# FFN stage prologue: the second half of batch 0's value mixing moved into the first slot, across the scalar and vector engines, with a later wait for the zero fills

A Trainium2 kernel in raw Bass, reviewed for correctness before it was run.

## The reference

~~~python
import numpy as np
import jax
import jax.numpy as jnp
def _softmax(x, axis=-1):
    return jax.nn.softmax(x, axis=axis)
def _gelu(x):
    return jax.nn.gelu(x, approximate=True)
def _silu(x):
    return jax.nn.silu(x)
def _sigmoid(x):
    return jax.nn.sigmoid(x)
def _layernorm(x, axis=-1, eps=1e-05):
    m = jnp.mean(x, axis=axis, keepdims=True)
    v = jnp.var(x, axis=axis, keepdims=True)
    return (x - m) / jnp.sqrt(v + eps)
def _scatter_add(tgt, idx, src, axis=0):
    return tgt.at[idx].add(src)
def _segment_sum(src, seg, n):
    return jax.ops.segment_sum(src, seg, n)
kernel_name = 'mk_flamingo_gated_d2_seqx_r4_4ac92a'
def setup_inputs(seed: int=0):
    np.random.seed(seed)
    _w = jnp.asarray
    def _rec_inputs():
        import jax
        import jax.numpy as jnp
        _rk = jax.random.key(seed)
        x = -0.0002928 + 1 * jax.random.normal(jax.random.fold_in(_rk, 1), (8, 256, 256), jnp.float32)
        _lenS = 256 - jax.random.randint(jax.random.fold_in(_rk, 7), (8,), 0, max(1, 256 // 4) + 1, jnp.int32)
        _lenS2 = 120 - jax.random.randint(jax.random.fold_in(_rk, 8), (8,), 0, max(1, 120 // 4) + 1, jnp.int32)
        _ctx_1024P = jax.random.normal(jax.random.fold_in(_rk, 11), (8, 16, 256), jnp.float32)
        _ctx_1024c = jax.random.dirichlet(jax.random.fold_in(_rk, 511), 0.3 * jnp.ones((16,), jnp.float32), (8, 120))
        _ctx_1024t = jnp.einsum('bsk,bkd->bsd', _ctx_1024c, _ctx_1024P)
        _ctx_1024t = _ctx_1024t * jax.lax.rsqrt(jnp.mean(jnp.square(_ctx_1024t)) + 1e-12) * 0.953939
        ctx_1024 = -1.39393e-06 + 0.999914 * (_ctx_1024t + 0.3 * jax.random.normal(jax.random.fold_in(_rk, 611), (8, 120, 256), jnp.float32))
        _validS = jnp.arange(256)[None, :] < _lenS[:, None]
        _validS2 = jnp.arange(120)[None, :] < _lenS2[:, None]
        _causal = jnp.tril(jnp.ones((256, 256), dtype=bool))
        mask_Bx1xS2_bk0 = jnp.logical_not(jnp.broadcast_to(_validS2[:, None, :], (8, 1, 120)))
        mask_SxS2_fk0 = jnp.where(jnp.broadcast_to(_validS2[0:1, :], (256, 120)), -1000000000.0, 0.0).astype(jnp.float32)
        mask_BxS2_bf0 = jnp.logical_not(jnp.ones((8, 120), dtype=bool))
        _g = jax.random.normal(jax.random.fold_in(_rk, 9001), (2, 2), jnp.float32)
        _g = jnp.sign(_g) * jnp.maximum(jnp.abs(_g), 1.0) + (_g == 0) * 1.0
        g_xattn = _g[0]
        g_ffn = _g[1]
        return (x, ctx_1024, mask_Bx1xS2_bk0, mask_SxS2_fk0, mask_BxS2_bf0, g_xattn, g_ffn)
    x, ctx_1024, mask_Bx1xS2_bk0, mask_SxS2_fk0, mask_BxS2_bf0, g_xattn, g_ffn = _rec_inputs()
    def _L0_xattn_setup():
        import jax, jax.numpy as jnp
        import numpy as np
        D_MODEL = 256
        NUM_HEADS = 16
        D_K = D_MODEL // NUM_HEADS
        SCALE = float(np.sqrt(D_K))
        key = jax.random.key(seed)
        ks = jax.random.split(key, 12)
        B, Lq, Lk = (2, 512, 512)
        inp = {'query': jax.random.normal(ks[0], (B, Lq, D_MODEL), jnp.float32), 'key': jax.random.normal(ks[1], (B, Lk, D_MODEL), jnp.float32), 'value': jax.random.normal(ks[2], (B, Lk, D_MODEL), jnp.float32), 'mask': jax.random.randint(ks[3], (B, 1, Lk), 0, 2).astype(bool), 'Wq': jax.random.normal(ks[4], (D_MODEL, D_MODEL), jnp.float32) * 0.02, 'bq': jnp.zeros((D_MODEL,), jnp.float32), 'Wk': jax.random.normal(ks[5], (D_MODEL, D_MODEL), jnp.float32) * 0.02, 'bk': jnp.zeros((D_MODEL,), jnp.float32), 'Wv': jax.random.normal(ks[6], (D_MODEL, D_MODEL), jnp.float32) * 0.02, 'bv': jnp.zeros((D_MODEL,), jnp.float32), 'Wo': jax.random.normal(ks[7], (D_MODEL, D_MODEL), jnp.float32) * 0.02, 'bo': jnp.zeros((D_MODEL,), jnp.float32)}
        return inp
    _L0_xattn_all = _L0_xattn_setup()
    _L0_xattn_in = {k: v for k, v in _L0_xattn_all.items() if k in ('Wq', 'bq', 'Wk', 'bk', 'Wv', 'bv', 'Wo', 'bo')}
    del _L0_xattn_all
    def _L0_ffn_setup():
        import jax, jax.numpy as jnp
        import numpy as np
        B, T, DIM = (2, 512, 256)
        H, DH, E, K = (16, 64, 8, 2)
        key = jax.random.key(seed)
        ks = jax.random.split(key, 7)
        s = 0.02
        return {'x': jax.random.normal(ks[0], (B, T, DIM), jnp.float32), 'Wq': jax.random.normal(ks[1], (H, DH, DIM), jnp.float32) * s, 'Wk': jax.random.normal(ks[2], (H, DH, DIM), jnp.float32) * s, 'Wv': jax.random.normal(ks[3], (E, DH, DIM), jnp.float32) * s, 'Ws': jax.random.normal(ks[4], (H, E, DIM), jnp.float32) * s, 'Wd': jax.random.normal(ks[5], (H, E, DIM), jnp.float32) * s, 'Wo': jax.random.normal(ks[6], (E, DIM, DH), jnp.float32) * s}
    _L0_ffn_all = _L0_ffn_setup()
    _L0_ffn_in = {k: v for k, v in _L0_ffn_all.items() if k in ('Wq', 'Wk', 'Wv', 'Ws', 'Wd', 'Wo')}
    del _L0_ffn_all
    def _L1_xattn_setup():
        import jax, jax.numpy as jnp
        import numpy as np
        B, S, E, H = (2, 512, 256, 16)
        D = E // H
        NEG = -1000000000.0
        key = jax.random.key(seed)
        ks = jax.random.split(key, 12)
        def xavier(k, shape):
            fan_in, fan_out = (shape[1], shape[0])
            lim = jnp.sqrt(6.0 / (fan_in + fan_out))
            return jax.random.uniform(k, shape, jnp.float32, -lim, lim)
        inp = {'Q_input': jax.random.normal(ks[0], (B, S, E), jnp.float32), 'K_input': jax.random.normal(ks[1], (B, S, E), jnp.float32), 'V_input': jax.random.normal(ks[2], (B, S, E), jnp.float32), 'causal_mask': jnp.where(jnp.tril(jnp.ones((S, S), bool)), 0.0, NEG).astype(jnp.float32), 'padding_mask': jnp.zeros((B, S), bool), 'W_q': xavier(ks[3], (E, E)), 'b_q': jnp.zeros((E,), jnp.float32), 'W_k': xavier(ks[4], (E, E)), 'b_k': jnp.zeros((E,), jnp.float32), 'W_v': xavier(ks[5], (E, E)), 'b_v': jnp.zeros((E,), jnp.float32), 'W_o': xavier(ks[6], (E, E)), 'b_o': jnp.zeros((E,), jnp.float32)}
        return inp
    _L1_xattn_all = _L1_xattn_setup()
    _L1_xattn_in = {k: v for k, v in _L1_xattn_all.items() if k in ('W_q', 'b_q', 'W_k', 'b_k', 'W_v', 'b_v', 'W_o', 'b_o')}
    del _L1_xattn_all
    def _L1_ffn_setup():
        import jax, jax.numpy as jnp
        import numpy as np
        D = 256
        H = 1024
        E = 12
        K = 3
        B, S = (1, 512)
        key = jax.random.key(seed)
        ks = jax.random.split(key, 6)
        scale = 0.02
        x = jax.random.normal(ks[0], (B, S, D), dtype=jnp.float32)
        Wg = jax.random.normal(ks[1], (D, E), dtype=jnp.float32) * scale
        Wup = jax.random.normal(ks[2], (E, D, H), dtype=jnp.float32) * scale
        bup = jax.random.normal(ks[3], (E, H), dtype=jnp.float32) * scale
        Wdown = jax.random.normal(ks[4], (E, H, D), dtype=jnp.float32) * scale
        bdown = jax.random.normal(ks[5], (E, D), dtype=jnp.float32) * scale
        return {'x': x, 'Wg': Wg, 'Wup': Wup, 'bup': bup, 'Wdown': Wdown, 'bdown': bdown}
    _L1_ffn_all = _L1_ffn_setup()
    _L1_ffn_in = {k: v for k, v in _L1_ffn_all.items() if k in ('Wg', 'Wup', 'bup', 'Wdown', 'bdown')}
    del _L1_ffn_all
    return {'x': x, 'ctx_1024': ctx_1024, 'mask_Bx1xS2_bk0': mask_Bx1xS2_bk0, 'mask_SxS2_fk0': mask_SxS2_fk0, 'mask_BxS2_bf0': mask_BxS2_bf0, 'g_xattn': g_xattn, 'g_ffn': g_ffn, 'L0_xattn_Wq': _L0_xattn_in['Wq'], 'L0_xattn_bq': _L0_xattn_in['bq'], 'L0_xattn_Wk': _L0_xattn_in['Wk'], 'L0_xattn_bk': _L0_xattn_in['bk'], 'L0_xattn_Wv': _L0_xattn_in['Wv'], 'L0_xattn_bv': _L0_xattn_in['bv'], 'L0_xattn_Wo': _L0_xattn_in['Wo'], 'L0_xattn_bo': _L0_xattn_in['bo'], 'L0_ffn_Wq': _L0_ffn_in['Wq'], 'L0_ffn_Wk': _L0_ffn_in['Wk'], 'L0_ffn_Wv': _L0_ffn_in['Wv'], 'L0_ffn_Ws': _L0_ffn_in['Ws'], 'L0_ffn_Wd': _L0_ffn_in['Wd'], 'L0_ffn_Wo': _L0_ffn_in['Wo'], 'L1_xattn_W_q': _L1_xattn_in['W_q'], 'L1_xattn_b_q': _L1_xattn_in['b_q'], 'L1_xattn_W_k': _L1_xattn_in['W_k'], 'L1_xattn_b_k': _L1_xattn_in['b_k'], 'L1_xattn_W_v': _L1_xattn_in['W_v'], 'L1_xattn_b_v': _L1_xattn_in['b_v'], 'L1_xattn_W_o': _L1_xattn_in['W_o'], 'L1_xattn_b_o': _L1_xattn_in['b_o'], 'L1_ffn_Wg': _L1_ffn_in['Wg'], 'L1_ffn_Wup': _L1_ffn_in['Wup'], 'L1_ffn_bup': _L1_ffn_in['bup'], 'L1_ffn_Wdown': _L1_ffn_in['Wdown'], 'L1_ffn_bdown': _L1_ffn_in['bdown']}
def reference(x, ctx_1024, mask_Bx1xS2_bk0, mask_SxS2_fk0, mask_BxS2_bf0, g_xattn, g_ffn, L0_xattn_Wq, L0_xattn_bq, L0_xattn_Wk, L0_xattn_bk, L0_xattn_Wv, L0_xattn_bv, L0_xattn_Wo, L0_xattn_bo, L0_ffn_Wq, L0_ffn_Wk, L0_ffn_Wv, L0_ffn_Ws, L0_ffn_Wd, L0_ffn_Wo, L1_xattn_W_q, L1_xattn_b_q, L1_xattn_W_k, L1_xattn_b_k, L1_xattn_W_v, L1_xattn_b_v, L1_xattn_W_o, L1_xattn_b_o, L1_ffn_Wg, L1_ffn_Wup, L1_ffn_bup, L1_ffn_Wdown, L1_ffn_bdown):
    import jax
    import jax.numpy as jnp
    def _L0_xattn_ref(query, key, value, mask, Wq, bq, Wk, bk, Wv, bv, Wo, bo):
        import jax, jax.numpy as jnp
        import numpy as np
        D_MODEL = 256
        NUM_HEADS = 16
        D_K = D_MODEL // NUM_HEADS
        SCALE = float(np.sqrt(D_K))
        B, Lq, _ = query.shape
        Lk = key.shape[1]
        Q = (query @ Wq + bq).reshape(B, Lq, NUM_HEADS, D_K).transpose(0, 2, 1, 3)
        K = (key @ Wk + bk).reshape(B, Lk, NUM_HEADS, D_K).transpose(0, 2, 1, 3)
        V = (value @ Wv + bv).reshape(B, Lk, NUM_HEADS, D_K).transpose(0, 2, 1, 3)
        scores = jnp.einsum('bhqd,bhkd->bhqk', Q, K) / SCALE
        m = mask[:, None, :, :]
        scores = jnp.where(m, -jnp.inf, scores)
        fully_masked = jnp.all(m, axis=-1, keepdims=True)
        scores = jnp.where(fully_masked, 0.0, scores)
        attn = jax.nn.softmax(scores, axis=-1)
        attn = jnp.where(fully_masked, 0.0, attn)
        out = jnp.einsum('bhqk,bhkd->bhqd', attn, V)
        out = out.transpose(0, 2, 1, 3).reshape(B, Lq, D_MODEL)
        return out @ Wo + bo
    def _L0_ffn_ref(x, Wq, Wk, Wv, Ws, Wd, Wo):
        import jax, jax.numpy as jnp
        import numpy as np
        B, T, DIM = (2, 512, 256)
        H, DH, E, K = (16, 64, 8, 2)
        scale = DH ** (-0.5)
        q = jnp.einsum('btc,hdc->bhtd', x, Wq)
        k = jnp.einsum('btc,hdc->bhtd', x, Wk)
        gate_v = jnp.einsum('btc,hec->bthe', x, Ws)
        w, sel = jax.lax.top_k(gate_v, K)
        wsig = jax.nn.sigmoid(w)
        oh = jax.nn.one_hot(sel, E, dtype=x.dtype)
        mix_v = jnp.einsum('bthk,bthke->bthe', wsig, oh)
        proj_v = jnp.einsum('btc,edc->bted', x, Wv)
        v = jnp.einsum('bthe,bted->bhtd', mix_v, proj_v)
        scores = jnp.einsum('bhid,bhjd->bhij', q * scale, k)
        probs = jax.nn.softmax(scores, axis=-1)
        attn = jnp.einsum('bhij,bhjd->bihd', probs, v)
        gate_o = jnp.einsum('btc,hec->bthe', x, Wd)
        _, sel_o = jax.lax.top_k(gate_o, K)
        mask_o = jax.nn.one_hot(sel_o, E, dtype=x.dtype).sum(axis=3)
        res = jnp.einsum('bthe,bthd,efd->bthf', mask_o, attn, Wo)
        return res.sum(axis=2)
    def _L1_xattn_ref(Q_input, K_input, V_input, causal_mask, padding_mask, W_q, b_q, W_k, b_k, W_v, b_v, W_o, b_o):
        import jax, jax.numpy as jnp
        import numpy as np
        B, S, E, H = (2, 512, 256, 16)
        D = E // H
        NEG = -1000000000.0
        b = Q_input.shape[0]
        def proj(x, W, bias):
            y = x @ W.T + bias
            return y.reshape(b, -1, H, D).transpose(0, 2, 1, 3)
        Q = proj(Q_input, W_q, b_q)
        K = proj(K_input, W_k, b_k)
        V = proj(V_input, W_v, b_v)
        scale = 1.0 / jnp.sqrt(jnp.float32(D))
        scores = jnp.einsum('bhqd,bhkd->bhqk', Q, K) * scale
        scores = jnp.where(padding_mask[:, None, None, :], NEG, scores)
        scores = scores + causal_mask
        attn = jax.nn.softmax(scores, axis=-1)
        ctx = jnp.einsum('bhqk,bhkd->bhqd', attn, V)
        ctx = ctx.transpose(0, 2, 1, 3).reshape(b, -1, E)
        return ctx @ W_o.T + b_o
    def _L1_ffn_ref(x, Wg, Wup, bup, Wdown, bdown):
        import jax, jax.numpy as jnp
        import numpy as np
        D = 256
        H = 1024
        E = 12
        K = 3
        B, S = (1, 512)
        gate_logits = jnp.einsum('bsd,de->bse', x, Wg)
        topw, sel = jax.lax.top_k(gate_logits, K)
        topw = jax.nn.softmax(topw.astype(jnp.float32), axis=-1).astype(x.dtype)
        cw = jnp.einsum('bsk,bske->bse', topw, jax.nn.one_hot(sel, E, dtype=x.dtype))
        h = jax.nn.gelu(jnp.einsum('bsd,edh->ebsh', x, Wup) + bup[:, None, None, :], approximate=False)
        y = jnp.einsum('ebsh,ehd->ebsd', h, Wdown) + bdown[:, None, None, :]
        return jnp.einsum('bse,ebsd->bsd', cw, y)
    x = x + jnp.tanh(g_xattn[0]) * _L0_xattn_ref(_layernorm(x, axis=-1), ctx_1024, ctx_1024, mask_Bx1xS2_bk0, L0_xattn_Wq, L0_xattn_bq, L0_xattn_Wk, L0_xattn_bk, L0_xattn_Wv, L0_xattn_bv, L0_xattn_Wo, L0_xattn_bo)
    x = x + jnp.tanh(g_ffn[0]) * _L0_ffn_ref(_layernorm(x, axis=-1), L0_ffn_Wq, L0_ffn_Wk, L0_ffn_Wv, L0_ffn_Ws, L0_ffn_Wd, L0_ffn_Wo)
    x = x + jnp.tanh(g_xattn[1]) * _L1_xattn_ref(_layernorm(x, axis=-1), ctx_1024, ctx_1024, mask_SxS2_fk0, mask_BxS2_bf0, L1_xattn_W_q, L1_xattn_b_q, L1_xattn_W_k, L1_xattn_b_k, L1_xattn_W_v, L1_xattn_b_v, L1_xattn_W_o, L1_xattn_b_o)
    x = x + jnp.tanh(g_ffn[1]) * _L1_ffn_ref(_layernorm(x, axis=-1), L1_ffn_Wg, L1_ffn_Wup, L1_ffn_bup, L1_ffn_Wdown, L1_ffn_bdown)
    return x
_drawn_inputs = setup_inputs
def setup_inputs(seed=0):
    import zlib
    import numpy as np
    out = dict(_drawn_inputs(seed))
    spreads = {'g_ffn': (-1.0, 0.6),
     'L0_xattn_bq': (0.0, 0.8),
     'L0_xattn_bk': (0.0, 2.0),
     'L0_xattn_bv': (0.0, 0.387),
     'L0_xattn_bo': (0.0, 0.1),
     'L1_xattn_b_q': (0.0, 0.355),
     'L1_xattn_b_k': (0.0, 2.0),
     'L1_xattn_b_v': (0.0, 0.1),
     'L1_xattn_b_o': (0.0, 0.1)}
    factors = {'L0_xattn_Wq': 8.0,
     'L0_xattn_Wk': 8.0,
     'L0_ffn_Wq': 8.0,
     'L0_ffn_Wk': 8.0,
     'L0_ffn_Wv': 3.109,
     'L0_ffn_Ws': 5.699,
     'L0_ffn_Wd': 5.109,
     'L0_ffn_Wo': 2.88,
     'L1_ffn_bup': 32.891,
     'L1_ffn_bdown': 7.813}
    for name, (base, spread) in spreads.items():
        noise = np.random.default_rng([zlib.crc32(name.encode()), seed]).standard_normal(out[name].shape)
        drawn = base * np.exp(spread * noise) if base else spread * noise
        out[name] = jnp.asarray(drawn.astype(out[name].dtype))
    for name, factor in factors.items():
        out[name] = (out[name] * factor).astype(out[name].dtype)
    return out
~~~

## The kernel before

This version passed the check below.

Parts that the change does not touch are left out, as marked.

~~~python
from contextlib import ExitStack
import numpy as np
import concourse.bass as bass
from concourse import mybir
from concourse.alu_op_type import AluOpType as ALU
ACT = mybir.ActivationFunctionType
AX_X = mybir.AxisListType.X
F32 = mybir.dt.float32
F16 = mybir.dt.float16
I32 = mybir.dt.int32
U8 = mybir.dt.uint8
P = 128
SPLIT = 64.0
UNSPLIT = 1.0 / SPLIT ** 2
NEG = -1.0e9
MASKED = -1.0e30
EPS = 1e-5
RSQRT_SEED = float(0x5F3759DF)
NEWTON_STEPS = 3
B, SQ, D = 8, 256, 256
SK = 120
H = 16
DK = D // H
DH = 64
# ... lines 25 to 27 left out
TILES = B * SQ // P
TPB = SQ // P
C = D // P
# ... lines 31 to 71 left out
SMALL_LOADS = 13
SETUP_BANKS = 4
STRAIGHT_AFTER = 11
def setup_stage(nc, a, s):
    with ExitStack() as ctx:
        sb = lambda name, shape, dt=F32: ctx.enter_context(nc.sbuf_tensor(name, shape, dt))
        sem = lambda name: ctx.enter_context(nc.semaphore(name))
# ... lines 79 to 88 left out
        ps = ctx.enter_context(nc.psum_tensor("setup_psum", [P, SETUP_BANKS + 1, 512], F32))
# ... lines 90 to 213 left out
def run_slots(eng, slot, drains):
# ... lines 215 to 221 left out
    for k in range(drains):
        slot(B + k, B // 2 + k // 2, k % 2)
def within(b, lo, hi=B):
    return not isinstance(b, int) or lo <= b < hi
def has_next(b):
    return within(b, 0, B - 1)
XN_T, CTX_T, Q_T, K_T, V_ = range(5)
XA_FRONT = 5
XA_FRONT_CREDIT = 1
XA_ACT = (XN_T, CTX_T, Q_T, K_T)
XA_LAG = 3
XA_UNITS = 8
HG = 4
BACK = 2 * TPB
def xattn_stage(nc, a, s, layer):
    t = f"x{layer}_"
    w = (s.w0, s.w1)[layer]
    with ExitStack() as ctx:
        sb = lambda name, shape, dt=F32: ctx.enter_context(nc.sbuf_tensor(t + name, shape, dt))
        sem = lambda name: ctx.enter_context(nc.semaphore(t + name))
# ... lines 242 to 265 left out
        ps = ctx.enter_context(nc.psum_tensor(t + "ps", [P, 8, 512], F32))
        front, back = ps[:, 0, :], ps[:, 1, :]
        S = lambda u: ps[:, 2 + u % 2, 0:HG * SK].rearrange("p (h k) -> p h k", h=HG)
        PT = lambda u: ps[0:SK, 4 + u % 2, :].rearrange("p (h q) -> p h q", h=HG)
        O = lambda ti: ps[:, 6 + ti, 0:H * (DK + 1)].rearrange("p (h d) -> p h d", h=H)
# ... lines 271 to 293 left out
        def earlier(b, par, u, lag, do):
            if u >= lag and within(b, 0):
                do(b, par, u - lag)
            elif u < lag and within(b, 1, B + 1):
                do(b - 1, 1 - par, u - lag + XA_UNITS)
        @block.sync
# ... lines 300 to 325 left out
        def _(act):
# ... lines 327 to 366 left out
            def slot(b, half, par):
                for u in range(XA_UNITS):
                    earlier(b, par, u, XA_LAG - 1, pt_part)
                    if has_next(b) and u - 1 in XA_ACT:
                        evacuate(b + 1, 1 - par, u - 1)
                    if within(b, 1, B + 1):
                        if u == 0:
                            back_hi(b - 1, 0)
                        if u == 4:
                            back_hi(b - 1, 1)
                    if within(b, 0):
                        exps(b, u)
                    if has_next(b) and u in (5, 6):
                        spread_keys(b + 1, 1 - par, u - 5)
            run_slots(act, slot, 1)
        @block.tensor
        def _(pe):
# ... lines 384 to 448 left out
            def slot(b, half, par):
                for u in range(XA_UNITS):
                    earlier(b, par, u, 1, transposes)
                    if within(b, 0) and u + 2 < XA_UNITS:
                        score(b, par, u + 2)
                    elif has_next(b) and u + 2 >= XA_UNITS:
                        score(b + 1, 1 - par, u + 2 - XA_UNITS)
                    earlier(b, par, u, XA_LAG, times_v)
                    if has_next(b) and u < XA_FRONT:
                        project(b + 1, half + par, 1 - par, u)
                    if within(b, 1, B + 1):
                        if u == 0:
                            back_product(b - 1, 0)
                        if u == 3:
                            back_transposes(b - 1, 1)
                        if u == 4:
                            back_product(b - 1, 1)
                    if u == 7 and within(b, 0):
                        back_transposes(b, 0)
            run_slots(pe, slot, 1)
        @block.vector
        def _(dve):
# ... lines 471 to 552 left out
                                         s.x[:, bass.ds(TPB * b + ti, 1), :], ALU.mult, ALU.add).then_inc(back_done, 1)
                dve.wait_ge(back_done, BACK + j + 1)
                chain(dve.tensor_tensor(s.xs[:], s.xs[:], s.bo[:, layer, :], ALU.add))
                chain(keep_tile(dve, chain, s, TPB * b + ti))
            chain = Chain(dve, front_step)
            normalised_x(0, 0)
            masks(0, 0, chain)
            find_live(0, chain)
            for j in range(XA_FRONT):
                evacuate(0, 0, j, chain)
            def slot(b, half, par):
                front_chain = Chain(dve, front_step, XA_FRONT_LINKS[layer], b + 1)
                core_chain = Chain(dve, core_step, XA_UNITS, b)
                last_chain = Chain(dve, back_step, 2 * XA_BACK_LINKS[layer], b - 1)
                for u in range(XA_UNITS):
                    if within(b, 0):
                        soft(b, par, u, core_chain)
                    if u == 0 and has_next(b):
                        normalised_x(b + 1, 1 - par)
                        masks(half + par, 1 - par, front_chain)
                    earlier(b, par, u, XA_LAG - 1, pt_part)
                    if has_next(b) and 1 <= u <= XA_FRONT:
                        evacuate(b + 1, 1 - par, u - 1, front_chain)
                    if within(b, 1, B + 1):
                        if u == 0:
                            back_lo(b - 1, 0)
                        if u == 1:
                            last_chain.n = XA_NORM_LINKS[layer]
                            update(b - 1, 0, last_chain)
                        if u == 3:
                            normalise(b - 1, 1 - par, 1, last_chain)
                        if u == 4:
                            back_lo(b - 1, 1)
                        if u == 5:
                            update(b - 1, 1, last_chain)
                            last_chain.close()
                    if u == 7 and within(b, 0):
                        normalise(b, par, 0, Chain(dve, back_step, 2 * XA_BACK_LINKS[layer], b))
                if has_next(b):
                    find_live(1 - par, front_chain)
                    front_chain.close()
            run_slots(dve, slot, 1)
            rsqrt_all(dve, Chain(dve, s.stage_step[layer]), s)
XA_FRONT_LINKS = (8, 8)
XA_BACK_LINKS = (7, 6)
XA_NORM_LINKS = (2, 1)
LAG = 2
F_XN, F_GATES, F_V, F_Q, F_K = 0, 1, 2, 4, 8
FF_FRONT = 12
FF_LAG = 3
FF_FRONT_CREDIT = 1
PARTS = TPB * E0
RING_PARTS = 4
Z_STEPS = {h: range(2 * (h - 4), 2 * (h - 4) + 2) for h in range(4, 8)}
V_STEPS = {h: range(3 * (h - 8), 3 * (h - 8) + 3) for h in range(8, 12)} | {12: range(12, 16)}
Z_STEPS |= {13: range(8, 10), 14: range(10, 13), 15: range(13, 16)}
GATES = 2 * H
def v_number(slot, n):
    if isinstance(slot, int) and slot <= 0:
        return PARTS * (slot + 1) + n
    return 2 * PARTS * slot + E0 + n
def z_number(slot, n):
    if isinstance(slot, int) and slot >= B - 1:
        return 2 * PARTS * (B - 1) + PARTS * (slot - B + 1) + n
    return 2 * PARTS * slot + n + (PARTS if n >= E0 else 0)
def ffn_stage(nc, a, s):
    t = "f_"
    with ExitStack() as ctx:
        sb = lambda name, shape, dt=F32: ctx.enter_context(nc.sbuf_tensor(t + name, shape, dt))
        sem = lambda name: ctx.enter_context(nc.semaphore(t + name))
        two = lambda name, shape, dt=F32: [sb(f"{name}{i}", shape, dt) for i in range(2)]
        xn = two("xn", [P, TPB, D])
        xt = two("xt", [P, 2, C, SQ], F16)
        qt = two("qt", [P, 2, H // 2, SQ], F16)
        kz = [sb(f"kz{i}", [P, 2, H, SQ], F16) for i in range(2)]
        g = sb("g", [P, TPB * GATES, E0])
        work, hit = sb("work", [P, TPB * GATES, E0]), sb("hit", [P, TPB * GATES, E0])
        sel = two("sel", [P, TPB, 2, H, E0])
        top = sb("top", [P, 3, TPB * GATES])
        mix = sb("mix", [P, TPB, H, E0])
        pv = sb("pv", [P, TPB, E0, DH])
        parts = [sb(f"part{i}", [P, H, DH]) for i in range(RING_PARTS)]
        vf = sb("vf", [P, H, DH])
        vh = two("vh", [P, 2, TPB, H, DH + 1], F16)
        mx, nb = two("mx", [P, TPB]), two("nb", [P, TPB])
        pr = two("pr", [P, TPB, SQ])
        pt = two("pt", [P, 2, TPB, TPB, P], F16)
        rs = two("rs", [P, 2 * TPB])
        at = two("at", [P, TPB, H, DH])
        selz = sb("selz", [P, TPB, H, E0])
        z = sb("z", [P, TPB, E0, DH])
        zt = sb("zt", [P, TPB, 2, E0 // 2, P], F16)
        ps = ctx.enter_context(nc.psum_tensor(t + "ps", [P, 8, 512], F32))
        front, back = ps[:, 0, :], ps[:, 1, :]
        S = lambda h: ps[:, 2 + h % 2, :].rearrange("p (t k) -> p t k", t=TPB)
        PT = lambda h: ps[:, 4 + h % 2, :]
        O = lambda h: ps[:, 6 + (h // 2) % 2, 0:4 * (DH + 1)].rearrange("p (h t d) -> p h t d", h=2, t=TPB)
        xn_ready = sem("xn_ready")
        front_ready = sem("front_ready")
        act_front = sem("act_front")
        front_done = sem("front_done")
        gates_ready = sem("gates_ready")
        selz_ready = sem("selz_ready")
        part_ready = sem("part_ready")
        part_used = sem("part_used")
        v_sum = sem("v_sum")
        v_hi = sem("v_hi")
        v_done = sem("v_done")
        at_ready = sem("at_ready")
        z_ready = sem("z_ready")
        s_ready = sem("s_ready")
        s_max = sem("s_max")
        p_ready = sem("p_ready")
# ... lines 666 to 672 left out
        back_done = sem("back_done")
        zeroed = sem("zeroed")
        front_step, core_step, norm_step, back_step = (
            sem("front_step"), sem("core_step"), sem("norm_step"), sem("back_step"))
        block = ctx.enter_context(nc.Block())
        def earlier(b, par, h, lag, do):
            if h >= lag and within(b, 0):
                do(b, par, h - lag)
            elif h < lag and within(b, 1, B + 1):
                do(b - 1, 1 - par, h - lag + H)
        @block.gpsimd
        def _(pool):
            chain = Chain(pool, zeroed)
            for par in range(2):
                chain(pool.memset(vh[par][:, 0, :, :, DH:DH + 1], 1.0))
                chain(pool.memset(vh[par][:, 1, :, :, DH:DH + 1], 0.0))
                chain(pool.memset(kz[par][:].rearrange("p l h k -> p (l h k)").bitcast(F32), 0.0))
            def v_part(slot, n):
                number = v_number(slot, n)
                pool.wait_ge(part_used, number + 1)
# ... lines 693 to 704 left out
            projected(0)
            for n in range(PARTS):
                v_part(-1, n)
            def slot(b, half, par):
                if within(b, 1, B + 1):
                    pool.wait_ge(selz_ready, b)
                    pool.wait_ge(at_ready, b)
                    for n in range(E0):
                        z_part(b, 1 - par, n)
                if has_next(b):
                    projected(b + 1)
                    for n in range(PARTS):
                        v_part(b, n)
                if within(b, 1, B + 1):
                    for n in range(E0, PARTS):
                        z_part(b, 1 - par, n)
            run_slots(pool, slot, 1)
        @block.scalar
        def _(act):
            act.sem_inc(p_ready, 2)
            def pt_part(b, par, h):
                act.wait_ge(pt_ready, 2 + H * b + h + 1)
                act.wait_ge(pv_done, H * b + h + 1)
                act.activation(pt[h % 2][:, 0].rearrange("p c t q -> p (c t q)"), PT(h), ACT.Copy,
                               scale=SPLIT).then_inc(pt_hi, 1)
            def evacuate(b, par, j):
                act.wait_ge(front_ready, FF_FRONT * b + j + 1)
                if j == F_XN:
                    ins = act.activation(xt[par][:, 0].rearrange("p c q -> p (c q)"), front, ACT.Copy, scale=SPLIT)
                elif j == F_GATES:
                    act.activation(g[:].rearrange("p a e -> p (a e)"), front, ACT.Copy, scale=UNSPLIT)
                    ins = act.activation(mix[:], front.rearrange("p (t v h e) -> p t v h e", t=TPB, v=2, h=H)[:, :, 0],
                                         ACT.Exp, scale=-UNSPLIT)
                elif j < F_Q:
                    ins = act.activation(pv[:, j - F_V].rearrange("p e d -> p (e d)"), front, ACT.Copy, scale=UNSPLIT)
                elif j < F_K:
                    r = j - F_Q
                    ins = act.activation(qt[par][:, 0, 2 * r:2 * r + 2, :].rearrange("p m q -> p (m q)"), front,
                                         ACT.Copy, scale=1.0 / SPLIT)
                else:
                    r = j - F_K
                    for odd in range(2):
                        rows = slice(DH * odd, DH * odd + DH)
                        ins = act.activation(kz[par][rows, 0, 4 * r + odd:4 * r + 4:2, :],
                                             front[rows, :].rearrange("p (m k) -> p m k", m=2), ACT.Copy, scale=1.0 / SPLIT)
                ins.then_inc(act_front, 1)
            def v_part(b, par, ti):
                act.wait_ge(v_sum, TPB * b + ti + 1)
                act.activation(vh[par][:, 0, ti, :, 0:DH], vf[:], ACT.Copy).then_inc(v_hi, 1)
            def exps(b, h):
                n = H * b + h
                act.wait_ge(s_max, n + 1)
                act.wait_ge(pt_ready, n + 1)
                for ti in range(TPB):
                    ins = act.activation(pr[h % 2][:, ti, :], S(h)[:, ti, :], ACT.Exp, bias=nb[h % 2][:, ti:ti + 1],
                                         scale=UNSPLIT / DH ** 0.5)
                ins.then_inc(p_ready, 1)
            def back_hi(b, ti):
                act.wait_ge(back_ready, BACK * b + 2 * ti + 1)
                act.wait_ge(back_done, BACK * b + 2 * ti + 2)
                act.activation(zt[:, ti, 0].rearrange("p c q -> p (c q)"), back, ACT.Copy).then_inc(act_back, 1)
            act.wait_ge(zeroed, 6)
            for j in range(FF_FRONT):
                evacuate(0, 0, j)
            for ti in range(TPB):
                v_part(0, 0, ti)
            def slot(b, half, par):
                for h in range(H):
                    earlier(b, par, h, FF_LAG - 1, pt_part)
                    if has_next(b):
                        if 0 <= h - 1 < FF_FRONT:
                            evacuate(b + 1, 1 - par, h - 1)
                        for ti in range(TPB):
                            if h == V_SUMMED[ti] + 1:
                                v_part(b + 1, 1 - par, ti)
                    if h == 1 and within(b, 2, B + 2):
                        back_hi(b - 2, 1)
                    if h == 9 and within(b, 1, B + 1):
                        back_hi(b - 1, 0)
                    if within(b, 0):
                        exps(b, h)
            run_slots(act, slot, 2)
        @block.tensor
        def _(pe):
            pe.sem_inc(pt_ready, 2)
            pe.sem_inc(pv_done, 2)
            pair = lambda ap, c, lo, n: tuple(ap[:, hl, c, lo:lo + n] for hl in range(2))
            def score(b, par, h):
                if h == 0:
                    pe.wait_ge(front_done, FF_FRONT_CREDIT + FF_FRONT * (b + 1))
                pe.wait_ge(p_ready, H * b + h + 1)
                for ti in range(TPB):
                    last = matmul3(pe, S(h)[:, ti, :],
                                   [(pair(qt[par], h // 2, ti * P, P), pair(kz[par], h, 0, SQ))])
                last.then_inc(s_ready, 1)
            def transposes(b, par, h):
                n = H * b + h
                pe.wait_ge(p_ready, 2 + n + 1)
                pe.wait_ge(pt_done, n + 1)
                for c in range(TPB):
                    for ti in range(TPB):
                        at_ = (c * TPB + ti) * P
                        last = pe.transpose(PT(h)[:, at_:at_ + P], pr[h % 2][:, ti, c * P:(c + 1) * P], s.ident[:])
                last.then_inc(pt_ready, 1)
            def times_v(b, par, h):
                if h == 0:
                    pe.wait_ge(v_done, TPB * (b + 1))
                if h % 2 == 0:
                    pe.wait_ge(o_done, H // 2 * b + h // 2 + 1)
                pe.wait_ge(pt_done, 2 + H * b + h + 1)
                for ti in range(TPB):
                    last = matmul3(pe, O(h)[:, h % 2, ti, :],
                                   [(tuple(pt[h % 2][:, hl, c, ti, :] for hl in range(2)),
                                     tuple(vh[par][:, hl, c, h, :] for hl in range(2))) for c in range(TPB)])
                last.then_inc(pv_done, 1)
            def project(b, par, j):
                pe.wait_ge(front_done, FF_FRONT * b + j + 1)
                if j == F_XN:
                    pe.wait_ge(xn_ready, b + 1)
                    for c in range(C):
                        for ti in range(TPB):
                            last = pe.transpose(front[:, c * SQ + ti * P:c * SQ + (ti + 1) * P],
                                                xn[par][:, ti, c * P:(c + 1) * P], s.ident[:])
                elif j == F_GATES:
                    for ti in range(TPB):
# ... lines 830 to 834 left out
                else:
                    w, r = (s.fq, j - F_Q) if j < F_K else (s.fk, j - F_K)
                    for m in range(2):
                        last = matmul3(pe, front[:, m * SQ:(m + 1) * SQ],
# ... lines 839 to 856 left out
            def slot(b, half, par):
                for h in range(H):
                    earlier(b, par, h, 1, transposes)
                    earlier(b, par, h, FF_LAG, times_v)
                    if has_next(b) and h < FF_FRONT:
                        project(b + 1, 1 - par, h)
                    if within(b, 0) and h + 2 < H:
                        score(b, par, h + 2)
                    elif has_next(b) and h + 2 >= H:
                        score(b + 1, 1 - par, h + 2 - H)
                    if within(b, 2, B + 2):
                        if h == 0:
                            back_transposes(b - 2, 1)
                        if h == 1:
                            back_product(b - 2, 1)
                    if within(b, 1, B + 1):
                        if h == 8:
                            back_transposes(b - 1, 0)
# ... lines 875 to 878 left out
        def _(dve):
# ... lines 880 to 904 left out
            def evacuate(b, par, j):
# ... lines 906 to 909 left out
                if j == F_XN:
                    ins = dve.scalar_tensor_tensor(xt[par][:, 1].rearrange("p c q -> p (c q)"), front, SPLIT,
                                                   xt[par][:, 0].rearrange("p c q -> p (c q)"), ALU.mult, ALU.subtract)
                elif j < F_K:
                    m = slice(2 * (j - F_Q), 2 * (j - F_Q) + 2)
                    ins = dve.scalar_tensor_tensor(qt[par][:, 1, m, :].rearrange("p m q -> p (m q)"), front, 1.0 / SPLIT,
                                                   qt[par][:, 0, m, :].rearrange("p m q -> p (m q)"), ALU.mult, ALU.subtract)
                else:
                    for odd in range(2):
                        rows = slice(DH * odd, DH * odd + DH)
                        hs = slice(4 * (j - F_K) + odd, 4 * (j - F_K) + 4, 2)
                        ins = dve.scalar_tensor_tensor(kz[par][rows, 1, hs, :],
                                                       front[rows, :].rearrange("p (m k) -> p m k", m=2),
                                                       1.0 / SPLIT, kz[par][rows, 0, hs, :], ALU.mult, ALU.subtract)
                ins.then_inc(front_done, 1)
            def normalised_x(b, par):
# ... lines 926 to 929 left out
                ins.then_inc(xn_ready, 1)
            def v_part(slot, n):
                ti, e, number = n // E0, n % E0, v_number(slot, n)
                if e == 0:
# ... lines 934 to 944 left out
                if e == E0 - 1:
                    dve.sem_inc(v_sum, 1)
            def v_lo(b, par, ti):
                dve.wait_ge(v_hi, TPB * b + ti + 1)
                dve.tensor_tensor(vh[par][:, 1, ti, :, 0:DH], vf[:], vh[par][:, 0, ti, :, 0:DH],
                                  ALU.subtract).then_inc(v_done, 1)
            def z_part(slot, n):
                ti, e, number = n // E0, n % E0, z_number(slot, n)
                dve.wait_ge(part_ready, number + 1)
                dve.tensor_reduce(z[:, ti, e, :], parts[n % RING_PARTS][:].rearrange("p h d -> p d h"), AX_X,
                                  ALU.add).then_inc(part_used, 1)
                if e == E0 - 1:
                    dve.wait_ge(part_used, RING_PARTS + number + 1)
                    dve.sem_inc(z_ready, 1)
            def maxima(b, h, chain):
                dve.wait_ge(s_ready, H * b + h + 1)
                dve.wait_ge(p_ready, H * b + h + 1)
                chain(dve.tensor_reduce(mx[h % 2][:], S(h), AX_X, ALU.max))
                dve.tensor_scalar(nb[h % 2][:], mx[h % 2][:], -UNSPLIT / DH ** 0.5, None, ALU.mult).then_inc(s_max, 1)
            def pt_part(b, par, h):
                dve.wait_ge(pt_hi, H * b + h + 1)
                dve.scalar_tensor_tensor(pt[h % 2][:, 1].rearrange("p c t q -> p (c t q)"), PT(h), SPLIT,
                                         pt[h % 2][:, 0].rearrange("p c t q -> p (c t q)"),
                                         ALU.mult, ALU.subtract).then_inc(pt_done, 1)
            def normalise(b, par, hp):
                chain = Chain(dve, norm_step, 1, H // 2 * b + hp)
                h = 2 * hp
                dve.wait_ge(pv_done, 2 + H * b + h + 2)
                r = rs[hp % 2][:].rearrange("p (h t) -> p h t", h=2)
                chain(dve.reciprocal(r, O(h)[:, :, :, DH]))
                for ti in range(TPB):
                    ins = dve.tensor_tensor(at[par][:, ti, h:h + 2, :], O(h)[:, :, ti, 0:DH], bcast(r[:, :, ti], DH), ALU.mult)
                ins.then_inc(o_done, 1)
            def back_lo(b, ti):
                dve.wait_ge(act_back, TPB * b + ti + 1)
                dve.tensor_tensor(zt[:, ti, 1].rearrange("p c q -> p (c q)"), back,
                                  zt[:, ti, 0].rearrange("p c q -> p (c q)"), ALU.subtract).then_inc(back_done, 1)
            def update(b, ti):
                chain = Chain(dve, back_step, UPDATE_LINKS, TPB * b + ti)
                j = BACK * b + 2 * ti + 1
                dve.wait_ge(back_ready, j + 1)
                dve.scalar_tensor_tensor(s.xs[:].unsqueeze(1), back[:, 0:D].unsqueeze(1), s.tgu[:, 2:3],
                                         s.x[:, bass.ds(TPB * b + ti, 1), :], ALU.mult, ALU.add).then_inc(back_done, 1)
                dve.wait_ge(back_done, BACK + j + 1)
                chain(keep_tile(dve, chain, s, TPB * b + ti))
                chain.close()
            chain = Chain(dve, front_step)
            normalised_x(0, 0)
            for j in range(F_Q):
                evacuate(0, 0, j)
            sigmoids(chain)
            for j in range(F_Q, F_K):
                gate_choice(0, j - F_Q, chain)
                evacuate(0, 0, j)
            gate_weights(0)
            for j in range(F_K, FF_FRONT):
                evacuate(0, 0, j)
                for n in range(2 * (j - F_K), 2 * (j - F_K) + 2):
                    v_part(-1, n)
            v_lo(0, 0, 0)
            for n in range(E0, PARTS):
                v_part(-1, n)
            v_lo(0, 0, 1)
            def slot(b, half, par):
                front_chain = Chain(dve, front_step, FF_FRONT_LINKS, b + 1)
                core_chain = Chain(dve, core_step, H, b)
                for h in range(H):
                    if within(b, 0):
                        maxima(b, h, core_chain)
                    if h == 0 and has_next(b):
                        normalised_x(b + 1, 1 - par)
                    if h == 0 and within(b, 1, B + 1):
                        dve.tensor_copy(selz[:], sel[1 - par][:, :, 1]).then_inc(selz_ready, 1)
                    earlier(b, par, h, FF_LAG - 1, pt_part)
                    if h % 2 == 1:
                        if h >= 5 and within(b, 0):
                            normalise(b, par, (h - 5) // 2)
                        elif h < 5 and within(b, 1, B + 1):
                            normalise(b - 1, 1 - par, (h - 5) // 2 + H // 2)
                            if h == 3:
                                dve.wait_ge(o_done, 2 + H // 2 * b)
                                dve.sem_inc(at_ready, 1)
                    if has_next(b) and 0 <= h - 1 < FF_FRONT:
                        evacuate(b + 1, 1 - par, h - 1)
                    if within(b, 2, B + 2):
                        if h == 1:
                            back_lo(b - 2, 1)
                        if h == 2:
                            update(b - 2, 1)
                    if within(b, 1, B + 1):
                        for n in Z_STEPS.get(h, ()):
                            z_part(b, n)
                        if h == 9:
                            back_lo(b - 1, 0)
                        if h == 10:
                            update(b - 1, 0)
                    if has_next(b):
                        for ti in range(TPB):
                            if h == V_SUMMED[ti] + 1:
                                v_lo(b + 1, 1 - par, ti)
                        for n in V_STEPS.get(h, ()):
                            v_part(b, n)
                        if h == GATES_STEP:
                            sigmoids(front_chain)
                        if GATES_STEP <= h < GATES_STEP + 4:
                            gate_choice(1 - par, h - GATES_STEP, front_chain)
                        if h == GATES_STEP + 3:
                            gate_weights(1 - par)
                            front_chain.close()
            run_slots(dve, slot, 2)
            rsqrt_all(dve, Chain(dve, s.stage_step[2]), s)
GATES_STEP = F_GATES + 1
V_SUMMED = [max(h for h in V_STEPS if E0 * ti + E0 - 1 in V_STEPS[h]) for ti in range(TPB)]
FF_FRONT_LINKS = 14
UPDATE_LINKS = 4
M = HID // P
BT = TPB * P
NB = (TOP1 * TILES * P + E1 * (BT - 1)) // BT
CHOICES = TOP1 * TILES
UP_PAIRS = M // 2
GATHER_GROUP = 4
LAST_TURN = (NB - 4) // 2
ROUTE_SEMS = ("xn_ready", "tr_ready", "tr_hi", "tr_done", "gate_done", "cw_exp", "cwt_ready",
              "cwt_done", "b_ready", "b_done", "dve_step", "cw_ready", "shifted", "masks_made",
              "sel_ready", "counted", "slots_ready", "experts_ready", "sent")
EXPERT_SEMS = ("up_hi", "up_split", "down_hi", "down_split", "turned", "xt_hi", "xt_split", "u_ready",
               "h_gelu", "h_hi", "h_done", "y_ready", "y_done")
LOAD_SEMS = tuple(f"{n}{i}" for n in ("u_loaded", "d_loaded", "x_loaded", "y_stored") for i in range(2))
COMBINE_SEMS = ("added", "stored", *(f"fetched{n}" for n in range(CHOICES // GATHER_GROUP)))
# ... lines 1074 to 1081 left out
def moe_stage(nc, a, s, out):
    t = "m_"
    rows_in, rows_out = s.rows_in, nc.dram_tensor("expert_out", (NB * BT, D), F32).ap()
    with ExitStack() as ctx:
        sb = lambda name, shape, dt=F32: ctx.enter_context(nc.sbuf_tensor(t + name, shape, dt))
        sems = {name: ctx.enter_context(nc.semaphore(t + name))
# ... lines 1088 to 1092 left out
        with ExitStack() as work:
            buf = lambda name, shape, dt=F32: work.enter_context(nc.sbuf_tensor(t + name, shape, dt))
# ... lines 1095 to 1099 left out
            ps = work.enter_context(nc.psum_tensor(t + "ps", [P, 8, 512], F32))
# ... lines 1101 to 1105 left out
class ExpertWeights:
# ... lines 1107 to 1114 left out
    def load_up(self, sp, j, par, turn=0, first=False):
        e = sp.value_load(self.expert_of[0:1, bass.ds(j, 1)], min_val=0, max_val=E1 - 1)
        if not first:
            sp.wait_ge(self.up_split, j + 1)
        sp.dma_start(self.uraw[par][:],
                     self.a["L1_ffn_Wup"][bass.ds(e, 1)].rearrange("o (c p) h -> (o p) c h", p=P)).then_inc(self.u_loaded[par], 16)
    def load_down(self, sp, j, par, turn=0, first=False):
        e = sp.value_load(self.expert_of[0:1, bass.ds(j, 1)], min_val=0, max_val=E1 - 1)
        if not first:
            sp.wait_ge(self.down_split, j + 1)
        sp.dma_start(self.draw[par][:],
                     self.a["L1_ffn_Wdown"][bass.ds(e, 1)].rearrange("o (m p) d -> (o p) m d", p=P)).then_inc(self.d_loaded[par], 16)
    def split_up_hi(self, act, j, par, turn, first=False):
        act.wait_ge(self.u_loaded[par], 16 * (turn + 1))
        if not first:
            act.wait_ge(self.u_ready, UP_PAIRS * (j + 1))
        act.activation(self.us[par][:, 0], self.uraw[par][:], ACT.Copy, scale=SPLIT).then_inc(self.up_hi, 1)
    def split_down_hi(self, act, j, par, turn, first=False):
        act.wait_ge(self.d_loaded[par], 16 * (turn + 1))
        if not first:
            act.wait_ge(self.y_ready, TPB * (j + 1))
        act.activation(self.dsp[par][:, 0], self.draw[par][:], ACT.Copy, scale=SPLIT).then_inc(self.down_hi, 1)
# ... lines 1137 to 1146 left out
def route(nc, s, t, sem, ps, xt, rows_in, slot_of, weight_of, expert_of, weights):
# ... lines 1148 to 1159 left out
    with ExitStack() as prep:
        sb = lambda name, shape, dt=F32: prep.enter_context(nc.sbuf_tensor(t + name, shape, dt))
# ... lines 1162 to 1177 left out
        G = ps[:, 2, 0:TILES * E1].rearrange("p (t e) -> p t e", t=TILES)
        RANK = ps[:, 3, 0:TILES * E1].rearrange("p (t e) -> p t e", t=TILES)
        TOTAL = ps[:, 4, 0:E1]
# ... lines 1181 to 1331 left out
def run_experts(nc, s, t, sem, ctx, ps, xg, xt, rows_in, rows_out, weights):
    sb = lambda name, shape, dt=F32: ctx.enter_context(nc.sbuf_tensor(t + name, shape, dt))
# ... lines 1334 to 1347 left out
    U = lambda q: ps[:, q, :].rearrange("p (m k) -> p m k", m=2)
    T = ps[:, UP_PAIRS, :]
    Y = lambda ti: ps[:, UP_PAIRS + 1 + ti, 0:D]
    def ahead(j, par, turn, n, do):
        if not isinstance(j, int) or j + n < NB:
            do(j + n, (par + n) % 2, turn + (par + n) // 2)
    @block.sync
    def _(sp):
# ... lines 1356 to 1366 left out
        def slot(j, par, turn):
            if not (isinstance(j, int) and j == 0):
                store(j - 1, 1 - par, turn)
            ahead(j, par, turn, 3, load_up)
# ... lines 1371 to 1441 left out
    def _(dve):
# ... lines 1443 to 1471 left out
        def slot(j, par, turn):
            ahead(j, par, turn, 2, up_part)
            if not (isinstance(j, int) and j == 0):
                output(j - 1, 1 - par, turn - (1 - par), not (isinstance(j, int) and j <= 2))
            ahead(j, par, turn, 1, hidden)
            ahead(j, par, turn, 2, rows_part)
# ... lines 1478 to 1507 left out
OUTPUTS = {"out": ((B, SQ, D), F32)}
def build(nc, a, out):
    s = Store()
    with ExitStack() as ctx:
        sb = lambda name, shape, dt=F32: ctx.enter_context(nc.sbuf_tensor(name, shape, dt))
# ... lines 1513 to 1522 left out
        s.stage_step = [ctx.enter_context(nc.semaphore(f"stage_step{i}")) for i in range(3)]
        s.rank = sb("rank", [P, E1])
        s.rows_in = nc.dram_tensor("expert_in", (NB * BT, D), F32).ap()
# ... lines 1526 to 1544 left out
def store_stage(nc, a, s, out):
    with ExitStack() as ctx:
        done = ctx.enter_context(nc.semaphore("out_stored"))
# ... lines 1548 to 1552 left out
STAGES = (0, "ffn", 1, "moe")
_INS = ['x', 'ctx_1024', 'mask_Bx1xS2_bk0', 'mask_SxS2_fk0', 'mask_BxS2_bf0', 'g_xattn', 'g_ffn',
# ... lines 1555 to 1559 left out
def kernel(**inputs):
# ... lines 1561 to 1566 left out
    for name in _INS:
        v = _np.ascontiguousarray(inputs[name])
        arrays[f"in_{name}"] = v
        drams[name] = nc.dram_tensor(f"in_{name}", v.shape, _mybir.dt.from_np(v.dtype), kind="ExternalInput").ap()
    out = nc.dram_tensor("out_0", (B, SQ, D), F32, kind="ExternalOutput").ap()
# ... lines 1572 to 1575 left out
~~~

## The change

The feed-forward stage used to finish both row tiles of batch 0's mixed V before its first slot began. Only the first tile now stays in the prologue. The eight parts of the second tile are summed on the vector engine during steps 0 to 2 of slot 0, and are split into high and low halves at step `FF_LAG`, just before the first `times_v` needs them. The scalar engine also starts batch 0's front evacuations without waiting for the pool engine's memsets, and waits only before the first write into `kz`. The aim is a shorter prologue with the same arithmetic.

~~~diff
--- before.py
+++ after.py
@@ -605,8 +605,9 @@
 RING_PARTS = 4
 Z_STEPS = {h: range(2 * (h - 4), 2 * (h - 4) + 2) for h in range(4, 8)}
 V_STEPS = {h: range(3 * (h - 8), 3 * (h - 8) + 3) for h in range(8, 12)} | {12: range(12, 16)}
 Z_STEPS |= {13: range(8, 10), 14: range(10, 13), 15: range(13, 16)}
+FIRST_V_STEPS = {0: range(8, 11), 1: range(11, 14), 2: range(14, 16)}
 GATES = 2 * H
 def v_number(slot, n):
     if isinstance(slot, int) and slot <= 0:
         return PARTS * (slot + 1) + n
@@ -762,15 +763,17 @@
             def back_hi(b, ti):
                 act.wait_ge(back_ready, BACK * b + 2 * ti + 1)
                 act.wait_ge(back_done, BACK * b + 2 * ti + 2)
                 act.activation(zt[:, ti, 0].rearrange("p c q -> p (c q)"), back, ACT.Copy).then_inc(act_back, 1)
-            act.wait_ge(zeroed, 6)
             for j in range(FF_FRONT):
+                if j == F_K:
+                    act.wait_ge(zeroed, 6)
                 evacuate(0, 0, j)
-            for ti in range(TPB):
-                v_part(0, 0, ti)
+            v_part(0, 0, 0)
             def slot(b, half, par):
                 for h in range(H):
+                    if h == FF_LAG and not within(b, 1, B + 2):
+                        v_part(0, 0, 1)
                     earlier(b, par, h, FF_LAG - 1, pt_part)
                     if has_next(b):
                         if 0 <= h - 1 < FF_FRONT:
                             evacuate(b + 1, 1 - par, h - 1)
@@ -1001,17 +1004,19 @@
                 evacuate(0, 0, j)
                 for n in range(2 * (j - F_K), 2 * (j - F_K) + 2):
                     v_part(-1, n)
             v_lo(0, 0, 0)
-            for n in range(E0, PARTS):
-                v_part(-1, n)
-            v_lo(0, 0, 1)
             def slot(b, half, par):
                 front_chain = Chain(dve, front_step, FF_FRONT_LINKS, b + 1)
                 core_chain = Chain(dve, core_step, H, b)
                 for h in range(H):
                     if within(b, 0):
                         maxima(b, h, core_chain)
+                    if not within(b, 1, B + 2):
+                        for n in FIRST_V_STEPS.get(h, ()):
+                            v_part(-1, n)
+                        if h == FF_LAG:
+                            v_lo(0, 0, 1)
                     if h == 0 and has_next(b):
                         normalised_x(b + 1, 1 - par)
                     if h == 0 and within(b, 1, B + 1):
                         dve.tensor_copy(selz[:], sel[1 - par][:, :, 1]).then_inc(selz_ready, 1)
~~~

## The check

The check is the build for the chip, then a run in the instruction-level simulator with its race detector on. The run must end, and the outputs must be finite and agree with the reference within bounds. The ways it can end:

A. it passes
B. a data race: two accesses to the same memory (SBUF, PSUM or DRAM) that nothing orders, a PSUM bank conflict among them
C. a semaphore race: a wait that different increments can meet, or an increment or clear that is not ordered with a wait and can change what the wait sees
D. deadlock or hang: instructions wait on each other for ever, whether the build finds the cycle, the simulator stops, or the run times out
E. NaN or inf turns up in an output or on the way
F. wrong values: finite, but they differ from the reference by more than the check allows
G. a read of memory that was never written or still holds another tile's data, or an access out of bounds
H. the build refuses the kernel: no space, an operand or instruction that the hardware rules do not allow, or a check of the builder such as low-precision accumulation
I. the chip stops the program with an error

## The review, before the run

**Guard.** `not within(b, 1, B + 2)` is true only for the integer slot 0. Symbolic slots and drain slots 8 and 9 give false. The moved code therefore runs once on each engine.

**Part ring.** Pool still produces numbers 0..15, then `v_number(0, n)` = 16..31. The vector engine consumes 0..7 in the prologue, then 8–10, 11–13 and 14–15 at h = 0, 1, 2, and 16 onwards from h = 8. The order and the counts are unchanged.

**`vf`, `vh`.** `v_lo(0, 0, 0)` waits on `v_hi` before the tile 1 sums start. ACT `v_part(0, 0, 1)` waits `v_sum` >= 2, `v_lo` waits `v_hi` >= 2, and `times_v` waits `v_done` >= 2. Safe.

**Deadlock.** PE h = 3 needs `v_done` 2. That needs DVE h = 3, then ACT h = 3, then DVE's part 15 at h = 2. DVE h = 2 and h = 3 need scores issued at PE h = 0 and 1, and exps from ACT h = 0 and 1. No cycle.

**`zeroed`.** Evacuations before `F_K` write `xt`, `g`, `mix`, `pv` and `qt`, which the memsets do not touch. The wait still precedes `kz` and both `vh` writes. Safe.

**`pv`.** It is single-buffered and Pool reads it for every part. ACT rewrites it for batch 1 at h = 3 (`F_V`). At that step `v_part(0, 0, 1)` with its `v_sum` wait comes first, so all sixteen reads are finished. Safe.

**`mix`: the least trusted place.** It is also a single buffer. Pool's `v_part(slot, n)` takes no parity, unlike `z_part(b, 1 - par, n)`. Its weights therefore come from single-buffered `mix`, not from `sel[par]`. The body is hidden, but no other shown buffer fits.

ACT writes all of `mix` in `evacuate(b + 1, 1 - par, F_GATES)`, through `ins = act.activation(mix[:], ...)`. In slot 0 that happens at h = 2, one step before the relocated `v_sum` wait at h = 3. The old code made ACT pass `v_sum` >= 2 before slot 0. Steady slots pass it at h = 13 of the previous slot. Only the new slot 0 reverses the order.

The other waits ACT passes by h = 2 do not cover this:
- `evacuate` waits only for `front_ready` >= 12 + 1 + 1 = 14, which PE's `project(1, 1, F_GATES)` gives.
- That projection waits `front_done` >= 14. With one credit, this means batch 0's twelve evacuations plus batch 1's `F_XN`.
- DVE evacuates `F_XN` at h = 1, after parts 11–13 and before parts 14 and 15.
- `exps(0, 1)` needs `s_max` 2, given at DVE h = 1. `pt_part(0, 0, 0)` needs only PE's transposes at h = 1.

So Pool's parts 0–13 are ordered before ACT's write. Parts 14 and 15 (tile 1, experts 6 and 7) are not. The ring lets them start once parts 10 and 11 are released, so they may be running or still pending. They read `mix` for tile 1 while ACT overwrites the whole tensor with batch 1's exponentials. The Trainium architecture overview says engines run independent streams and synchronise only through semaphores, and no semaphore connects these two.

DVE's own in-place `sigmoids` at h = 2 follows parts 14–15 in its stream, so that writer is covered. The raw `Exp` write on ACT is not.

**`g`.** Batch 0's `gate_choice` calls finish before later batch 0 `front_done` increments. Safe.

**Numerics and shapes.** Operands and sum order are identical. If the race went undetected, a late read would give batch 0 wrong V values.

Chances: A 11%, B 79%, C 2%, D 2%, E 1%, F 3%, G 1%, H 0.5%, I 0.5%.

Forecast: B.

## The result

The version failed with a data race.

~~~text
RaceCondition: Single-core race (core 0)
WRITE(f_mix) without proper synchronization with prior op READ(f_mix) which is Pool instruction #121, but this WRITE is only synchronized with Pool instructions through #120.
Prior Instruction I-3919 :  PL TensorTensor wait:S[f_part_used]>=15 out=[dt.float32@f_part2_set:[[1024, 128], [1, 1024]]] in=[dt.float32@f_pv_set+896:[[1024, 128], [0, 16], [1, 64]], dt.float32@f_mix_set+134:[[256, 128], [8, 16], [0, 64]]] op=AluOpType.mult  update:S[f_part_ready]++1
Current Instruction I-4501 : ACT Activation out=[dt.float32@f_mix_set:[[256, 128], [1, 256]]] in=[dt.float32@f_ps_set:[[4096, 128], [256, 2], [1, 128]], 0, -0.000244140625, 0] func=ActivationFunctionType.Exp  update:S[f_act_front]++1
~~~

## The repair

A later version passed the same check. Against the failing version:

~~~diff
--- before.py
+++ after.py
@@ -600,19 +600,19 @@
 F_XN, F_GATES, F_V, F_Q, F_K = 0, 1, 2, 4, 8
 FF_FRONT = 12
 FF_LAG = 3
 FF_FRONT_CREDIT = 1
 PARTS = TPB * E0
 RING_PARTS = 4
 Z_STEPS = {h: range(2 * (h - 4), 2 * (h - 4) + 2) for h in range(4, 8)}
 V_STEPS = {h: range(3 * (h - 8), 3 * (h - 8) + 3) for h in range(8, 12)} | {12: range(12, 16)}
 Z_STEPS |= {13: range(8, 10), 14: range(10, 13), 15: range(13, 16)}
-FIRST_V_STEPS = {0: range(8, 11), 1: range(11, 14), 2: range(14, 16)}
+FIRST_V_STEPS = {0: range(8, 12), 1: range(12, 16)}
 GATES = 2 * H
 def v_number(slot, n):
     if isinstance(slot, int) and slot <= 0:
         return PARTS * (slot + 1) + n
     return 2 * PARTS * slot + E0 + n
 def z_number(slot, n):
     if isinstance(slot, int) and slot >= B - 1:
         return 2 * PARTS * (B - 1) + PARTS * (slot - B + 1) + n
     return 2 * PARTS * slot + n + (PARTS if n >= E0 else 0)
~~~

## Why

The fault is the split of batch 0's second tile over three steps, `FIRST_V_STEPS = {0: range(8, 11), 1: range(11, 14), 2: range(14, 16)}`, set against the scalar engine's rewrite of `mix` in slot 0. `mix` is one buffer, declared `mix = sb("mix", [P, TPB, H, E0])`. In slot 0 the scalar engine reaches `evacuate(b + 1, 1 - par, h - 1)` with `j == F_GATES` at h = 2. There it writes all of `mix` for batch 1 with `ACT.Exp, scale=-UNSPLIT`. The message shows this write with scale -0.000244140625, which is -1/4096.

The prior read is identified by its operands. It waits `S[f_part_used]>=15`, which is `number + 1` for number 14. The `mix` offset 134 is 128 + 6, so row tile 1 and expert 6. The `pv` offset 896 is 512 + 6 * 64, the same tile and expert. `f_part2_set` fits 14 % 4 = 2. So this is batch 0's part 14.

What orders the write is a chain of counts:
- ACT waits `front_ready` >= 12 + 1 + 1 = 14.
- PE gives that in `project(1, 1, F_GATES)`, which waits `front_done` >= 14.
- With one credit, 14 means twelve evacuations of batch 0 and `F_XN` of batch 1.
- DVE evacuates that `F_XN` at h = 1, after the parts listed for h = 0 and 1.

In the failing version those parts end at 13. The body of the vector engine's `v_part` is left out, but its sibling `z_part` waits for Pool's `part_ready` before each reduction. With the same wait here, Pool's reads through part 13 are ordered before the write. Parts 14 and 15 are reduced at h = 2, after the evacuation, and nothing reaches ACT from them in time. The wait that would cover them is `act.wait_ge(v_sum, TPB * b + ti + 1)` in the relocated `v_part(0, 0, 1)`, and it stands at h = 3, one step too late. The message says the same: the write is synchronised through Pool #120 but not #121. If each part is one Pool instruction, #120 is part 13. The body of Pool's `v_part` is left out, so that count is inferred.

Before the change, ACT ran `v_part` for both tiles in the prologue and so passed `v_sum` >= 2 before slot 0. Later slots pass the corresponding wait at h = 13 of the slot before.

The repair changes one line: `FIRST_V_STEPS = {0: range(8, 12), 1: range(12, 16)}`. All sixteen parts are now reduced by h = 1. In the vector engine's step the parts stand before `evacuate(b + 1, 1 - par, h - 1)`. The chain therefore becomes: Pool's read of part 15, `part_ready`, the reduction, `F_XN`'s `front_done`, PE's `front_ready`, ACT's write. This cures the race with existing semaphores, since the write can no longer run until every read is complete. The order and count of parts through the ring do not change.

The moved `zeroed` wait, the ACT and DVE work at `h == FF_LAG`, and the guard `not within(b, 1, B + 2)` are untouched by the repair. They passed with it, so none of them had to change, although moving the scalar engine's `v_sum` wait to h = 3 is what removed the old ordering.

The run names only part 14. That part 15 was equally exposed follows from the code. Whether the simulated values came out wrong is not shown.

## On a chip

Yes, it can do harm: the Trainium architecture overview says engines run in parallel, synchronise only through semaphores, and that unsynchronised access to the same memory is a real hazard. If Pool ran late, parts 14 and 15 would weight batch 0's tile 1, experts 6 and 7, wholly or partly with batch 1's exponentials and give wrong values. Whether the timing would ever let ACT overtake Pool is not shown.

## The review in hindsight

The review was right on the letter, the buffer, the two engines and the exact boundary. The deciding step was to follow the ACT write back through the counts: "That projection waits `front_done` >= 14", then "DVE evacuates `F_XN` at h = 1, after parts 11–13 and before parts 14 and 15." That gave "Pool's parts 0–13 are ordered before ACT's write. Parts 14 and 15 (tile 1, experts 6 and 7) are not", which agrees with the tool's #120 and #121.

It also inferred from the missing parity argument in Pool's `v_part(slot, n)` that the weights come from `mix`, and the tool's operand list confirms this.

One small weakness does not affect the forecast. The review calls `sigmoids` an in-place writer of `mix`, but that body is left out above, so the statement was an assumption.

## What to carry to other kernels

When work moves from a prologue into a loop's first trip, list every single-buffered operand that the moved work reads, and find where that trip first overwrites each one. Here `pv` was covered by the relocated `v_sum` wait at h = 3, while `mix` was overwritten at h = 2. Count the semaphore chain behind the overwrite to the last consumer step it really covers. The repair moved parts 11, 14 and 15 one step earlier, which put the last two inside an existing chain, with no new wait.
